# Attention output projection: start-up loads regrouped and reordered so that they overlap the reciprocal of the softmax sums

A Trainium2 kernel in raw Bass, reviewed for correctness before it was run.

## The reference

~~~python
import numpy as np
import jax
import jax.numpy as jnp
def _softmax(x, axis=-1):
    return jax.nn.softmax(x, axis=axis)
def _gelu(x):
    return jax.nn.gelu(x, approximate=True)
def _silu(x):
    return jax.nn.silu(x)
def _sigmoid(x):
    return jax.nn.sigmoid(x)
def _layernorm(x, axis=-1, eps=1e-05):
    m = jnp.mean(x, axis=axis, keepdims=True)
    v = jnp.var(x, axis=axis, keepdims=True)
    return (x - m) / jnp.sqrt(v + eps)
def _scatter_add(tgt, idx, src, axis=0):
    return tgt.at[idx].add(src)
def _segment_sum(src, seg, n):
    return jax.ops.segment_sum(src, seg, n)
kernel_name = 'mk_xattn_seq_d1_seqx_r2_4a6faf'
def setup_inputs(seed: int=0):
    np.random.seed(seed)
    _w = jnp.asarray
    def _rec_inputs():
        import jax
        import jax.numpy as jnp
        _rk = jax.random.key(seed)
        x = -1.394e-06 + 0.9999 * jax.random.normal(jax.random.fold_in(_rk, 1), (2, 2048, 512), jnp.float32)
        _lenS = 2048 - jax.random.randint(jax.random.fold_in(_rk, 7), (2,), 0, max(1, 2048 // 4) + 1, jnp.int32)
        _lenS2 = 77 - jax.random.randint(jax.random.fold_in(_rk, 8), (2,), 0, max(1, 77 // 4) + 1, jnp.int32)
        _ctx_1024P = jax.random.normal(jax.random.fold_in(_rk, 11), (2, 16, 512), jnp.float32)
        _ctx_1024c = jax.random.dirichlet(jax.random.fold_in(_rk, 511), 0.3 * jnp.ones((16,), jnp.float32), (2, 77))
        _ctx_1024t = jnp.einsum('bsk,bkd->bsd', _ctx_1024c, _ctx_1024P)
        _ctx_1024t = _ctx_1024t * jax.lax.rsqrt(jnp.mean(jnp.square(_ctx_1024t)) + 1e-12) * 0.953939
        ctx_1024 = -0.000292821 + 1.00034 * (_ctx_1024t + 0.3 * jax.random.normal(jax.random.fold_in(_rk, 611), (2, 77, 512), jnp.float32))
        return (x, ctx_1024)
    x, ctx_1024 = _rec_inputs()
    def _L0_xattn_setup():
        import jax, jax.numpy as jnp
        import numpy as np
        D, H, DFF, MD = (512, 16, 2048, 128)
        B, TS, TT = (8, 256, 256)
        EPS = 1e-06
        def _ln(x, s, b):
            m = jnp.mean(x, axis=-1, keepdims=True)
            v = jnp.mean((x - m) ** 2, axis=-1, keepdims=True)
            return (x - m) * jax.lax.rsqrt(v + EPS) * s + b
        def _rel_bias(emb, qlen, klen):
            q = jnp.arange(qlen)[:, None]
            k = jnp.arange(klen)[None, :]
            rp = k - q
            bucket = jnp.where(rp < 0, jnp.minimum(-rp, MD - 1), jnp.minimum(rp, MD - 1) + MD)
            return emb[bucket].transpose(2, 0, 1)
        def _mha(xq, xkv, w_in, b_in, w_out, b_out, bias):
            Bq, Tq, _ = xq.shape
            Tk = xkv.shape[1]
            hd = D // H
            wq, wk, wv = jnp.split(w_in, 3, axis=0)
            bq, bk, bv = jnp.split(b_in, 3, axis=0)
            q = (xq @ wq.T + bq).reshape(Bq, Tq, H, hd).transpose(0, 2, 1, 3)
            k = (xkv @ wk.T + bk).reshape(Bq, Tk, H, hd).transpose(0, 2, 1, 3)
            v = (xkv @ wv.T + bv).reshape(Bq, Tk, H, hd).transpose(0, 2, 1, 3)
            scores = jnp.einsum('bhqd,bhkd->bhqk', q, k) / jnp.sqrt(jnp.asarray(hd, xq.dtype))
            scores = scores + bias[None]
            attn = jax.nn.softmax(scores, axis=-1)
            out = jnp.einsum('bhqk,bhkd->bhqd', attn, v)
            out = out.transpose(0, 2, 1, 3).reshape(Bq, Tq, D)
            return out @ w_out.T + b_out
        key = jax.random.key(seed)
        ks = jax.random.split(key, 40)
        std = 0.02
        def n(i, shape):
            return jax.random.normal(ks[i], shape, dtype=jnp.float32) * std
        return {'src': jax.random.normal(ks[0], (B, TS, D), dtype=jnp.float32), 'tgt': jax.random.normal(ks[1], (B, TT, D), dtype=jnp.float32), 'enc_in_w': n(2, (3 * D, D)), 'enc_in_b': jnp.zeros((3 * D,)), 'enc_out_w': n(3, (D, D)), 'enc_out_b': jnp.zeros((D,)), 'enc_ff1_w': n(4, (DFF, D)), 'enc_ff1_b': jnp.zeros((DFF,)), 'enc_ff2_w': n(5, (D, DFF)), 'enc_ff2_b': jnp.zeros((D,)), 'enc_n1_s': jnp.ones((D,)), 'enc_n1_b': jnp.zeros((D,)), 'enc_n2_s': jnp.ones((D,)), 'enc_n2_b': jnp.zeros((D,)), 'enc_rel': n(6, (2 * MD, H)), 'dec_sa_in_w': n(7, (3 * D, D)), 'dec_sa_in_b': jnp.zeros((3 * D,)), 'dec_sa_out_w': n(8, (D, D)), 'dec_sa_out_b': jnp.zeros((D,)), 'dec_ca_in_w': n(9, (3 * D, D)), 'dec_ca_in_b': jnp.zeros((3 * D,)), 'dec_ca_out_w': n(10, (D, D)), 'dec_ca_out_b': jnp.zeros((D,)), 'dec_ff1_w': n(11, (DFF, D)), 'dec_ff1_b': jnp.zeros((DFF,)), 'dec_ff2_w': n(12, (D, DFF)), 'dec_ff2_b': jnp.zeros((D,)), 'dec_n1_s': jnp.ones((D,)), 'dec_n1_b': jnp.zeros((D,)), 'dec_n2_s': jnp.ones((D,)), 'dec_n2_b': jnp.zeros((D,)), 'dec_n3_s': jnp.ones((D,)), 'dec_n3_b': jnp.zeros((D,)), 'dec_rel_self': n(13, (2 * MD, H)), 'dec_rel_cross': n(14, (2 * MD, H))}
    _L0_xattn_all = _L0_xattn_setup()
    _L0_xattn_in = {k: v for k, v in _L0_xattn_all.items() if k in ('enc_in_w', 'enc_in_b', 'enc_out_w', 'enc_out_b', 'enc_ff1_w', 'enc_ff1_b', 'enc_ff2_w', 'enc_ff2_b', 'enc_n1_s', 'enc_n1_b', 'enc_n2_s', 'enc_n2_b', 'enc_rel', 'dec_sa_in_w', 'dec_sa_in_b', 'dec_sa_out_w', 'dec_sa_out_b', 'dec_ca_in_w', 'dec_ca_in_b', 'dec_ca_out_w', 'dec_ca_out_b', 'dec_ff1_w', 'dec_ff1_b', 'dec_ff2_w', 'dec_ff2_b', 'dec_n1_s', 'dec_n1_b', 'dec_n2_s', 'dec_n2_b', 'dec_n3_s', 'dec_n3_b', 'dec_rel_self', 'dec_rel_cross')}
    del _L0_xattn_all
    return {'x': x, 'ctx_1024': ctx_1024, 'L0_xattn_enc_in_w': _L0_xattn_in['enc_in_w'], 'L0_xattn_enc_in_b': _L0_xattn_in['enc_in_b'], 'L0_xattn_enc_out_w': _L0_xattn_in['enc_out_w'], 'L0_xattn_enc_out_b': _L0_xattn_in['enc_out_b'], 'L0_xattn_enc_ff1_w': _L0_xattn_in['enc_ff1_w'], 'L0_xattn_enc_ff1_b': _L0_xattn_in['enc_ff1_b'], 'L0_xattn_enc_ff2_w': _L0_xattn_in['enc_ff2_w'], 'L0_xattn_enc_ff2_b': _L0_xattn_in['enc_ff2_b'], 'L0_xattn_enc_n1_s': _L0_xattn_in['enc_n1_s'], 'L0_xattn_enc_n1_b': _L0_xattn_in['enc_n1_b'], 'L0_xattn_enc_n2_s': _L0_xattn_in['enc_n2_s'], 'L0_xattn_enc_n2_b': _L0_xattn_in['enc_n2_b'], 'L0_xattn_enc_rel': _L0_xattn_in['enc_rel'], 'L0_xattn_dec_sa_in_w': _L0_xattn_in['dec_sa_in_w'], 'L0_xattn_dec_sa_in_b': _L0_xattn_in['dec_sa_in_b'], 'L0_xattn_dec_sa_out_w': _L0_xattn_in['dec_sa_out_w'], 'L0_xattn_dec_sa_out_b': _L0_xattn_in['dec_sa_out_b'], 'L0_xattn_dec_ca_in_w': _L0_xattn_in['dec_ca_in_w'], 'L0_xattn_dec_ca_in_b': _L0_xattn_in['dec_ca_in_b'], 'L0_xattn_dec_ca_out_w': _L0_xattn_in['dec_ca_out_w'], 'L0_xattn_dec_ca_out_b': _L0_xattn_in['dec_ca_out_b'], 'L0_xattn_dec_ff1_w': _L0_xattn_in['dec_ff1_w'], 'L0_xattn_dec_ff1_b': _L0_xattn_in['dec_ff1_b'], 'L0_xattn_dec_ff2_w': _L0_xattn_in['dec_ff2_w'], 'L0_xattn_dec_ff2_b': _L0_xattn_in['dec_ff2_b'], 'L0_xattn_dec_n1_s': _L0_xattn_in['dec_n1_s'], 'L0_xattn_dec_n1_b': _L0_xattn_in['dec_n1_b'], 'L0_xattn_dec_n2_s': _L0_xattn_in['dec_n2_s'], 'L0_xattn_dec_n2_b': _L0_xattn_in['dec_n2_b'], 'L0_xattn_dec_n3_s': _L0_xattn_in['dec_n3_s'], 'L0_xattn_dec_n3_b': _L0_xattn_in['dec_n3_b'], 'L0_xattn_dec_rel_self': _L0_xattn_in['dec_rel_self'], 'L0_xattn_dec_rel_cross': _L0_xattn_in['dec_rel_cross']}
def reference(x, ctx_1024, L0_xattn_enc_in_w, L0_xattn_enc_in_b, L0_xattn_enc_out_w, L0_xattn_enc_out_b, L0_xattn_enc_ff1_w, L0_xattn_enc_ff1_b, L0_xattn_enc_ff2_w, L0_xattn_enc_ff2_b, L0_xattn_enc_n1_s, L0_xattn_enc_n1_b, L0_xattn_enc_n2_s, L0_xattn_enc_n2_b, L0_xattn_enc_rel, L0_xattn_dec_sa_in_w, L0_xattn_dec_sa_in_b, L0_xattn_dec_sa_out_w, L0_xattn_dec_sa_out_b, L0_xattn_dec_ca_in_w, L0_xattn_dec_ca_in_b, L0_xattn_dec_ca_out_w, L0_xattn_dec_ca_out_b, L0_xattn_dec_ff1_w, L0_xattn_dec_ff1_b, L0_xattn_dec_ff2_w, L0_xattn_dec_ff2_b, L0_xattn_dec_n1_s, L0_xattn_dec_n1_b, L0_xattn_dec_n2_s, L0_xattn_dec_n2_b, L0_xattn_dec_n3_s, L0_xattn_dec_n3_b, L0_xattn_dec_rel_self, L0_xattn_dec_rel_cross):
    import jax
    import jax.numpy as jnp
    def _L0_xattn_ref(src, tgt, enc_in_w, enc_in_b, enc_out_w, enc_out_b, enc_ff1_w, enc_ff1_b, enc_ff2_w, enc_ff2_b, enc_n1_s, enc_n1_b, enc_n2_s, enc_n2_b, enc_rel, dec_sa_in_w, dec_sa_in_b, dec_sa_out_w, dec_sa_out_b, dec_ca_in_w, dec_ca_in_b, dec_ca_out_w, dec_ca_out_b, dec_ff1_w, dec_ff1_b, dec_ff2_w, dec_ff2_b, dec_n1_s, dec_n1_b, dec_n2_s, dec_n2_b, dec_n3_s, dec_n3_b, dec_rel_self, dec_rel_cross):
        import jax, jax.numpy as jnp
        import numpy as np
        D, H, DFF, MD = (512, 16, 2048, 128)
        B, TS, TT = (8, 256, 256)
        EPS = 1e-06
        def _ln(x, s, b):
            m = jnp.mean(x, axis=-1, keepdims=True)
            v = jnp.mean((x - m) ** 2, axis=-1, keepdims=True)
            return (x - m) * jax.lax.rsqrt(v + EPS) * s + b
        def _rel_bias(emb, qlen, klen):
            q = jnp.arange(qlen)[:, None]
            k = jnp.arange(klen)[None, :]
            rp = k - q
            bucket = jnp.where(rp < 0, jnp.minimum(-rp, MD - 1), jnp.minimum(rp, MD - 1) + MD)
            return emb[bucket].transpose(2, 0, 1)
        def _mha(xq, xkv, w_in, b_in, w_out, b_out, bias):
            Bq, Tq, _ = xq.shape
            Tk = xkv.shape[1]
            hd = D // H
            wq, wk, wv = jnp.split(w_in, 3, axis=0)
            bq, bk, bv = jnp.split(b_in, 3, axis=0)
            q = (xq @ wq.T + bq).reshape(Bq, Tq, H, hd).transpose(0, 2, 1, 3)
            k = (xkv @ wk.T + bk).reshape(Bq, Tk, H, hd).transpose(0, 2, 1, 3)
            v = (xkv @ wv.T + bv).reshape(Bq, Tk, H, hd).transpose(0, 2, 1, 3)
            scores = jnp.einsum('bhqd,bhkd->bhqk', q, k) / jnp.sqrt(jnp.asarray(hd, xq.dtype))
            scores = scores + bias[None]
            attn = jax.nn.softmax(scores, axis=-1)
            out = jnp.einsum('bhqk,bhkd->bhqd', attn, v)
            out = out.transpose(0, 2, 1, 3).reshape(Bq, Tq, D)
            return out @ w_out.T + b_out
        Ts, Tt = (src.shape[1], tgt.shape[1])
        eb = _rel_bias(enc_rel, Ts, Ts)
        x = src
        x = x + _mha(_ln(x, enc_n1_s, enc_n1_b), _ln(x, enc_n1_s, enc_n1_b), enc_in_w, enc_in_b, enc_out_w, enc_out_b, eb)
        h = _ln(x, enc_n2_s, enc_n2_b)
        x = x + (jax.nn.relu(h @ enc_ff1_w.T + enc_ff1_b) @ enc_ff2_w.T + enc_ff2_b)
        memory = x
        causal = jnp.where(jnp.arange(Tt)[None, :] > jnp.arange(Tt)[:, None], -jnp.inf, 0.0)
        sb = _rel_bias(dec_rel_self, Tt, Tt) + causal[None]
        cb = _rel_bias(dec_rel_cross, Tt, Ts)
        y = tgt
        yn = _ln(y, dec_n1_s, dec_n1_b)
        y = y + _mha(yn, yn, dec_sa_in_w, dec_sa_in_b, dec_sa_out_w, dec_sa_out_b, sb)
        y = y + _mha(_ln(y, dec_n2_s, dec_n2_b), memory, dec_ca_in_w, dec_ca_in_b, dec_ca_out_w, dec_ca_out_b, cb)
        h = _ln(y, dec_n3_s, dec_n3_b)
        y = y + (jax.nn.relu(h @ dec_ff1_w.T + dec_ff1_b) @ dec_ff2_w.T + dec_ff2_b)
        return y
    x = _L0_xattn_ref(ctx_1024, x, L0_xattn_enc_in_w, L0_xattn_enc_in_b, L0_xattn_enc_out_w, L0_xattn_enc_out_b, L0_xattn_enc_ff1_w, L0_xattn_enc_ff1_b, L0_xattn_enc_ff2_w, L0_xattn_enc_ff2_b, L0_xattn_enc_n1_s, L0_xattn_enc_n1_b, L0_xattn_enc_n2_s, L0_xattn_enc_n2_b, L0_xattn_enc_rel, L0_xattn_dec_sa_in_w, L0_xattn_dec_sa_in_b, L0_xattn_dec_sa_out_w, L0_xattn_dec_sa_out_b, L0_xattn_dec_ca_in_w, L0_xattn_dec_ca_in_b, L0_xattn_dec_ca_out_w, L0_xattn_dec_ca_out_b, L0_xattn_dec_ff1_w, L0_xattn_dec_ff1_b, L0_xattn_dec_ff2_w, L0_xattn_dec_ff2_b, L0_xattn_dec_n1_s, L0_xattn_dec_n1_b, L0_xattn_dec_n2_s, L0_xattn_dec_n2_b, L0_xattn_dec_n3_s, L0_xattn_dec_n3_b, L0_xattn_dec_rel_self, L0_xattn_dec_rel_cross)
    return x
_drawn_inputs = setup_inputs
def setup_inputs(seed=0):
    import zlib
    import numpy as np
    out = dict(_drawn_inputs(seed))
    spreads = {'L0_xattn_enc_in_b': (0.0, 0.8),
     'L0_xattn_enc_out_b': (0.0, 0.428),
     'L0_xattn_enc_ff1_b': (0.0, 0.8),
     'L0_xattn_enc_ff2_b': (0.0, 0.388),
     'L0_xattn_enc_n1_s': (1.0, 0.6),
     'L0_xattn_enc_n1_b': (0.0, 0.8),
     'L0_xattn_enc_n2_s': (1.0, 0.6),
     'L0_xattn_enc_n2_b': (0.0, 0.8),
     'L0_xattn_dec_sa_in_b': (0.0, 0.1),
     'L0_xattn_dec_sa_out_b': (0.0, 0.1),
     'L0_xattn_dec_ca_in_b': (0.0, 0.1),
     'L0_xattn_dec_ca_out_b': (0.0, 0.1),
     'L0_xattn_dec_ff1_b': (0.0, 0.1),
     'L0_xattn_dec_ff2_b': (0.0, 0.1),
     'L0_xattn_dec_n1_s': (1.0, 0.6),
     'L0_xattn_dec_n1_b': (0.0, 0.404),
     'L0_xattn_dec_n2_s': (1.0, 0.6),
     'L0_xattn_dec_n2_b': (0.0, 2.0),
     'L0_xattn_dec_n3_s': (1.0, 0.2),
     'L0_xattn_dec_n3_b': (0.0, 0.322)}
    factors = {'L0_xattn_enc_rel': 200.0, 'L0_xattn_dec_rel_self': 64.0, 'L0_xattn_dec_rel_cross': 200.0}
    for name, (base, spread) in spreads.items():
        noise = np.random.default_rng([zlib.crc32(name.encode()), seed]).standard_normal(out[name].shape)
        drawn = base * np.exp(spread * noise) if base else spread * noise
        out[name] = jnp.asarray(drawn.astype(out[name].dtype))
    for name, factor in factors.items():
        out[name] = (out[name] * factor).astype(out[name].dtype)
    return out
~~~

## The kernel before

This version passed the check below.

Parts that the change does not touch are left out, as marked.

~~~python
from contextlib import ExitStack
import concourse.bass as bass
from concourse import mybir
F32 = mybir.dt.float32
F32R = mybir.dt.float32r
ALU = mybir.AluOpType
ACT = mybir.ActivationFunctionType
AX_X = mybir.AxisListType.X
P = 128
B, T, S, D, H, DFF = 2, 2048, 77, 512, 16, 2048
HD = D // H
KC = D // P
FC = DFF // P
TOK = B * T
GW = 512
NG = TOK // GW
GB = T // GW
TT = GW // P
HC = P // HD
NPAIR = H // 2
KB = T // P
SP = S + 1
VW = HD + 1
QK = 3 * HD + 1
SCALE = float(HD) ** -0.5
EPS = 1e-6
NEG = -1.0e30
GL = 384
SE = B * S
class Core:
# ... lines 31 to 46 left out
    def sb(self, name, shape, dt=F32):
        return self.scopes[-1][0].enter_context(self.nc.sbuf_tensor(name, shape, dt))
    def ps(self, name, shape):
        return self.scopes[-1][0].enter_context(self.nc.psum_tensor(name, shape, F32))
    def sem(self, name):
        self.scopes[-1][2].append(self.scopes[-1][0].enter_context(self.nc.semaphore(name)))
# ... lines 53 to 55 left out
    def block(self):
        return self.scopes[-1][1].enter_context(self.nc.Block())
def raw(ap):
    return ap.bitcast(F32)
def product(pe, out, terms):
    n = 3 * len(terms)
# ... lines 62 to 70 left out
def encoder(k, io, dr, ident, identr):
    nc = k.nc
    with k:
# ... lines 74 to 80 left out
        vrow = k.sb("enc_vrow", [S, 2, D])
        bias = k.sb("enc_bias", [S, HC, KC, S])
        G = k.sb("rel_rows", [H, 5, GL])
        far_sa = k.sb("rel_far_sa", [H, 1])
# ... lines 85 to 96 left out
        rden = k.sb("enc_rden", [S, H])
        prT = k.sb("enc_prT", [S, HC, KC, S])
        oT = k.sb("enc_oT", [P, KC, B, S])
        x1 = k.sb("enc_x1", [P, KC, SE])
# ... lines 101 to 110 left out
        BO = BQK + 2 * KC
        BF1 = BO + KC
        BF2 = BF1 + FC
        BCK = BF2 + KC
        UNITS = ([("mean", 0), ("var", 0)] + [("qk", m) for m in range(2 * KC)] + [("v", b) for b in range(B)]
# ... lines 116 to 123 left out
        def _(sp):
# ... lines 125 to 127 left out
            sp.dma_start(wqkv[:], io["enc_wqkv"]).then_inc(s["wqkv"], 16)
            sp.dma_start(vrow[:], io["enc_vrow"].partition_broadcast(S)).then_inc(s["vrow"], 16)
            sp.dma_start(wo[:], io["enc_wo"]).then_inc(s["wo"], 16)
            sp.dma_start(wff1[:], io["enc_wff1"]).then_inc(s["wff1"], 16)
            sp.dma_start(wff2[:], io["enc_wff2"]).then_inc(s["wff2"], 16)
            sp.dma_start(wkv[:], io["enc_wkv"]).then_inc(s["wkv"], 16)
            sp.wait_ge(s["g"], 2)
            sp.dma_start(dr["rows"].ap(), G[:]).then_inc(s["gs"], 16)
            sp.wait_ge(s["gs"], 16)
            W = 5 * GL
            sp.dma_start(dr["en_B"].ap(), bass.AP(dr["rows"], 4 * GL + S - 1, [[W, H], [-1, S], [1, S]])).then_inc(s["gs"], 16)
            sp.wait_ge(s["gs"], 32)
            for j in range(HC):
                sp.dma_start(bias[:, j, :, :],
                             dr["en_B"].ap().rearrange("(c j) p k -> j p c k", j=HC)[j]).then_inc(s["bias"], 16)
            sp.dma_start(dr["sa_T"].ap(), bass.AP(dr["rows"], P - 1, [[W, H], [-1, P], [1, 2 * P]])).then_inc(s["gx"], 16)
            sp.dma_start(dr["sa_U"].ap(), bass.AP(dr["rows"], GL + P - 1, [[W, H], [-1, P], [1, 2 * P]])).then_inc(s["gx"], 16)
            sp.dma_start(dr["ca_T"].ap(), bass.AP(dr["rows"], 2 * GL + S - 1, [[W, H], [-1, S], [1, 2 * P]])).then_inc(s["gx"], 16)
            sp.dma_start(dr["ca_U"].ap(), bass.AP(dr["rows"], 3 * GL + 2 * P - 1, [[W, H], [-1, 2 * P], [1, S]])).then_inc(s["gx"], 16)
            sp.wait_ge(s["cl"], KC)
            for b in range(B):
                for hl, t in enumerate((ckh, ckl)):
                    sp.dma_start(dr["ck"].ap()[b, hl].rearrange("(c p) t -> p c t", p=P),
                                 raw(t[:, :, b * S:(b + 1) * S])).then_inc(s["out"], 16)
            sp.wait_ge(s["cv"], B)
            for b in range(B):
                sp.dma_start(dr["cv"].ap()[:, b].rearrange("a p e -> p a e"),
                             cv[:, b].rearrange("p (a h) e -> p a (h e)", a=NPAIR)).then_inc(s["out"], 16)
            sp.wait_ge(s["gx"], 64)
# ... lines 157 to 164 left out
        def _(pe):
# ... lines 166 to 174 left out
            for n, (kind, m) in enumerate(UNITS):
# ... lines 176 to 193 left out
                elif kind == "att":
# ... lines 195 to 197 left out
                    else:
                        pe.wait_ge(s["ptc"], HC * m)
                    for j in range(HC):
                        rows = slice(j * HD, (j + 1) * HD)
                        for c in range(KC):
                            last = pe.matmul(head[j][0:S, c, 0:S], qk[rows, c, m * S:(m + 1) * S],
                                             qk[rows, KC + c, m * S:(m + 1) * S], start=True, stop=True)
                    last.then_inc(s["st"], 1)
                    pe.wait_ge(s["nrm"], m + 1)
                    for j in range(HC):
                        for c in range(KC):
                            last = pe.transpose(head[j][0:S, c, 0:S], sc[:, j * KC + c, :], ident[0:S, 0:S])
                    last.then_inc(s["pt"], 1)
                    pe.wait_ge(s["ptc"], HC * (m + 1))
                    pe.wait_ge(s["v"], B)
                    for j in range(HC):
                        for c in range(KC):
                            h = c * HC + j
                            last = pe.matmul(out[j * HD:(j + 1) * HD, c * S:(c + 1) * S],
                                             v[:, m, h * HD:(h + 1) * HD], prT[:, j, c, :], start=True, stop=True)
                elif kind == "o":
                    pe.wait_ge(s["wo"], 16)
# ... lines 220 to 253 left out
        def _(dve):
            dve.memset(ones[:], 1.0 / D).then_inc(s["ones"], 1)
            dve.memset(cv[:, :, :, HD:VW], 1.0).then_inc(s["one"], 1)
            dve.wait_ge(s["grow"], 16)
            dve.tensor_copy(far_sa[:], G[:, 0, 2 * P + P - 2:2 * P + P - 1]).then_inc(s["gx0"], 1)
# ... lines 259 to 268 left out
            for n, (kind, m) in enumerate(UNITS):
# ... lines 270 to 298 left out
                elif kind == "att":
                    dve.wait_ge(s["st"], m + 1)
                    dve.wait_ge(s["bias"], 16 * HC)
                    for j in range(HC):
                        dve.scalar_tensor_tensor(sc[:, j * KC:(j + 1) * KC, :], head[j][0:S, :, 0:S], SCALE,
                                                 bias[:, j, :, :], ALU.mult, ALU.add).then_inc(s["sc"], 1)
                    dve.wait_ge(s["sc"], HC * (m + 1))
                    dve.tensor_reduce(mx[:], sc[:], AX_X, ALU.max).then_inc(s["mx"], 1)
                    dve.wait_ge(s["mx"], m + 1)
# ... lines 308 to 316 left out
                    dve.wait_ge(s["pt"], m + 1)
                    for j in range(HC):
                        dve.tensor_copy(prT[:, j, :, :], head[j][0:S, :, 0:S]).then_inc(s["ptc"], 1)
                    ready(n)
# ... lines 321 to 341 left out
                else:
                    ready(n)
                    dve.wait_ge(s["one"], 1)
                    dve.tensor_tensor(cv[:, m, :, 0:HD], out[0:S, :].rearrange("p (h d) -> p h d", h=H),
                                      vrow[:, 1, :].rearrange("p (h d) -> p h d", h=H), ALU.add).then_inc(s["cv"], 1)
class SplitWeights:
# ... lines 348 to 453 left out
def decoder_qkv(k, io, dr, ident):
    nc = k.nc
    NM = 2 * KC + TT
    with k:
        wh = k.sb("qkv_wh", [P, KC, 3 * D], F32R)
        wl = k.sb("qkv_wl", [P, KC, 3 * D], F32R)
        W = SplitWeights(k, "qkv_w", [(io["sa_wqkv"][:, c], wh[:, c, :], wl[:, c, :]) for c in range(KC)], 3 * D)
        lncols = k.sb("qkv_lncols", [P, 2, KC])
        bcol = k.sb("qkv_bcol", [P, 2 * KC])
        bvrow = k.sb("qkv_bvrow", [P, D])
        x = k.sb("qkv_x", [P, 2, TT, D])
        qst = k.sb("qkv_qst", [P, 4, 2, GW], F32R)
        vst = k.sb("qkv_vst", [P, 2, NPAIR, TT, 2, VW])
        ring = [k.ps(f"qkv_ring{i}", [P, GW]) for i in range(4)]
        norm = Norm(k, "ln1", lncols, ident)
        s = k.sems("qkv", "cols x0 x1 mm hi ev one q0 q1 q2 q3 v0 v1")
        block = k.block()
        @block.sync
        def _(sp):
# ... lines 473 to 475 left out
            load_x(Step(0, 0))
            sp.dma_start(lncols[:], io["ln1"]).then_inc(s["cols"], 16)
            sp.dma_start(bcol[:], io["sa_bqk"]).then_inc(s["cols"], 16)
            sp.dma_start(bvrow[:], io["sa_bv"].partition_broadcast(P)).then_inc(s["cols"], 16)
            for n in range(KC):
                W.load(sp, n)
# ... lines 482 to 521 left out
        def _(act):
# ... lines 523 to 525 left out
            def slot(g, left):
                if left:
                    norm.root(act, g + 1)
                for m in range(2 * KC):
# ... lines 530 to 533 left out
                    act.activation(qst[:, m % 4, 0, :], ring[m % 4][:], ACT.Identity,
                                   bias=bcol[:, m:m + 1]).then_inc(s["hi"], 1)
            run(act, NG, slot)
        @block.vector
        def _(dve):
            dve.memset(vst[:, :, :, :, :, HD:VW].rearrange("p a b c d e -> p (a b c d e)"), 1.0).then_inc(s["one"], 1)
            dve.wait_ge(s["x0"], 16)
            norm.normalise(dve, Step(0, 0), x[:, 0])
# ... lines 542 to 546 left out
            def slot(g, left):
# ... lines 548 to 550 left out
                for m in range(NM):
# ... lines 552 to 554 left out
                    if m < 2 * KC:
                        dve.wait_ge(s["hi"], 2 * KC * g + m + 1)
                        dve.scalar_tensor_tensor(qst[:, m % 4, 1, :], out[:], bcol[:, m:m + 1],
                                                 raw(qst[:, m % 4, 0, :]), ALU.add, ALU.subtract).then_inc(s["ev"], 1)
                    else:
                        i = m - 2 * KC
                        dve.wait_ge(s["mm"], NM * g + m + 1)
                        if i == 0:
                            waits(dve, s[f"v{g.par}"], 16 * g.uses)
                        dve.tensor_tensor(vst[:, g.par, :, i, :, 0:HD], out[:].rearrange("p (a h d) -> p a h d", a=NPAIR, h=2),
                                          bvrow[:].rearrange("p (a h d) -> p a h d", a=NPAIR, h=2), ALU.add)\
                           .then_inc(s["ev"], 1)
# ... lines 567 to 595 left out
TURN = (None, None)
TURN_AFTER = 2
# ... lines 598 to 619 left out
def attention(k, name, dr, ident, identr, causal, weights):
    nc = k.nc
    N = NPAIR * B
    nbuf, ahead = (2, 1) if causal else (4, 2)
    unroll = nbuf
    KR = P if causal else S
    NK = T if causal else SP
    NKB = KB if causal else 1
    units, msteps = units_of(causal), max_steps_of(causal)
    opens = [min(u for u in range(len(units)) if units[u][0] == g) for g in range(GB)]
    NU, NM = len(units), len(msteps)
# ... lines 631 to 633 left out
    NCH = max(r[3] for _, r in msteps if r) + 1
    near = [u for u in range(NU) if units[u][3]]
    NB = len(near)
# ... lines 637 to 639 left out
    NW = NM - 1
# ... lines 641 to 646 left out
    with k:
# ... lines 648 to 665 left out
        def _(sp):
            def load(n):
                pair, b = place(n)
                waits(sp, s["av"], NU * n - (nbuf - 1) * NU + 1)
                to, done = n.par, s[f"in{n.par}"]
                q, kk = dr["qk"][0], dr["qk"][1] if causal else dr["ck"].ap()[b]
                rows = pair.cols(2 * HD)
                if causal:
                    heads = pair.cols(2)
                    sp.dma_start(raw(ub[to][:]), dr["sa_U"].ap()[heads].rearrange("h p j -> p h j")).then_inc(done, 16)
                for part_n, half in enumerate(halves):
                    if part_n:
# ... lines 678 to 680 left out
                    for part_, hl in enumerate((0, 0, 1)):
                        sp.dma_start(raw(qs[to][part_ * HD:(part_ + 1) * HD, :, half]),
                                     q[hl, rows, tok].rearrange("(h d) t -> d h t", d=HD)).then_inc(done, 16)
                    for part_, hl in enumerate((0, 1, 0)):
                        sp.dma_start(raw(ks[to][part_ * HD:(part_ + 1) * HD, :, cols]),
                                     kk[hl, rows, keys].rearrange("(h d) t -> d h t", d=HD)).then_inc(done, 16)
                heads = pair.cols(2)
                if causal:
                    sp.dma_start(vs[to][:].rearrange("p k h e -> p k (h e)"),
                                 dr["v"][pair.cols(1), :, b * KB:(b + 1) * KB, :].rearrange("a p k e -> (a p) k e"))\
                      .then_inc(done, 16)
                    sp.dma_start(tb[to][:], dr["sa_T"].ap()[heads].rearrange("h p j -> p h j")).then_inc(done, 16)
                else:
                    sp.dma_start(vs[to][:].rearrange("p k h e -> p k (h e)"),
                                 dr["cv"].ap()[pair.cols(1), b:b + 1].rearrange("a k p e -> (a p) k e")).then_inc(done, 16)
                    sp.dma_start(tb[to][:], dr["ca_T"].ap()[heads].rearrange("h p j -> p h j")).then_inc(done, 16)
                    for i in range(2):
                        sp.dma_start(raw(ub[to][:, i, :, 0:S]), dr["ca_U"].ap()[heads][i].rearrange("(a p) j -> p a j", p=P))\
                          .then_inc(done, 16)
            def store(n, g):
# ... lines 701 to 707 left out
            def row(n, half):
                sp.wait_ge(s["red"], NM * n + turns[half] + 2)
                for h in range(2):
                    sp.dma_start(raw(qs[n.par][3 * HD:QK, h, half * T // 2:(half + 1) * T // 2]),
                                 raw(neg[h * KB // 2:(h + 1) * KB // 2, half])).then_inc(s[f"row{half}"], 16)
            for n in range(ahead):
# ... lines 714 to 740 left out
        def _(pe):
            for name_ in ("exp", "av", "out", "red"):
                pe.sem_inc(s[name_], 1)
            def max_step(n, a):
# ... lines 745 to 756 left out
                for c0, h, qb, k0, w, bias in mms:
                    last = pe.matmul(out[:, c0:c0 + w], qs[n.par][0:3 * HD, h, qb * P:(qb + 1) * P],
                                     ks[n.par][0:3 * HD, h, k0:k0 + w], start=True, stop=bias is None)
                    if bias:
                        b0, u0, bw = bias
# ... lines 762 to 807 left out
                    if u in near:
                        act.wait_ge(s["bias"], NB * n + near.index(u) + 1)
                    else:
                        act.wait_ge(s["scores"], NU * n + u + 1)
                    waits(act, s["av"], NU * n + u)
                    act.activation(pr[:, u % 2, :, 0:w], st[u % 2][0:KR, :, 0:w], ACT.Exp,
                                   scale=SCALE).then_inc(s["exp"], 1)
            run(act, N, slot, unroll, nbuf)
        @block.vector
        def _(dve):
            for t in ks:
                dve.memset(raw(t[3 * HD:QK]), 1.0).then_inc(s["init"], 1)
            dve.memset(part[:], NEG).then_inc(s["init"], 1)
            if not causal:
                for t, u_ in zip(ks, ub):
                    dve.memset(raw(t[0:3 * HD, :, S:SP]), 0.0).then_inc(s["init"], 1)
                    dve.memset(raw(u_[:, :, :, S:SP]), 0.0).then_inc(s["init"], 1)
            for t in ov:
                dve.memset(t[:], 0.0).then_inc(s["init"], 1)
            for t in mp:
                dve.memset(t[:], 0.0).then_inc(s["init"], 1)
            dve.wait_ge(s["init"], inits)
            def reduce(n, a):
                _, red = msteps[a]
                dve.wait_ge(s["chunk"], NM * n + a + 1)
                if a in turns:
                    half = turns.index(a)
                    waits(dve, s[f"row{half}"], 32 * n)
                    dve.tensor_scalar(neg[:, half], mp[a % 2][0:KB, 0:P], -1.0, None, ALU.mult).then_inc(s["red"], 1)
                    return
                w, h, qb, chunk = red
                if a == 0:
                    waits(dve, s["max"], 2 * n)
                if causal:
                    dve.tensor_reduce(part[:, h, qb, chunk:chunk + 1], mp[a % 2][:, 0:w], AX_X, ALU.max)\
                       .then_inc(s["red"], 1)
                else:
                    dve.tensor_reduce(part[:, :, qb:qb + 2, 0], mp[a % 2][:].rearrange("p (h i k) -> p h i k", h=2, i=2)[:, :, :, 0:w],
                                      AX_X, ALU.max).then_inc(s["red"], 1)
                if a in last_of:
                    half = last_of.index(a)
                    dve.wait_ge(s["red"], NM * n + a + 2)
                    dve.tensor_reduce(rmax[:, half].rearrange("p (h b) -> p h b", h=2),
                                      part[:, :, half * KB // 2:(half + 1) * KB // 2, :], AX_X, ALU.max)\
                       .then_inc(s["max"], 1)
            def bias(n, u):
                _, _, _, w, t0 = units[u]
                if w:
                    dve.wait_ge(s["scores"], NU * n + u + 1)
                    tile = st[u % 2][0:KR, :, 0:w]
                    dve.tensor_tensor(tile, tile, tb[n.par][:, :, t0:t0 + w], ALU.add).then_inc(s["bias"], 1)
            def empty(n, u):
                if u in ends:
                    g = ends[u]
                    dve.wait_ge(s["av"], NU * n + u + 2)
                    waits(dve, s[f"st{g % 2}"], (32 * GB // 2) * n + 32 * (g // 2))
                    dve.tensor_copy(osb[:, g % 2, :], ov[g % 2][:]).then_inc(s["out"], 1)
            for n in range(ahead):
                for a in range(NM - (n == ahead - 1)):
                    reduce(Step(0, n, unroll, nbuf), a)
            bias(Step(0, 0, unroll, nbuf), 0)
            def slot(n, left):
                for u in range(NU):
                    if u + 1 < NU:
                        bias(n, u + 1)
                    elif left:
                        bias(n + 1, 0)
                    if u:
                        empty(n, u - 1)
                    for d, a in steps_at.get(u, ()):
                        if left >= d:
                            reduce(n + d, a)
                empty(n, NU - 1)
            run(dve, N, slot, unroll, nbuf)
def attention_out(k, name, io, dr, ident, w, src, dst, wq):
    nc = k.nc
    wo_h, wo_l = w
    with k:
        ot = k.sb(f"{name}o_ot", [P, 2, KC, GW])
        rb = k.sb(f"{name}o_rb", [P, 2, KC, GW])
        oh = k.sb(f"{name}o_oh", [P, 2, KC, GW], F32R)
        ol = k.sb(f"{name}o_ol", [P, 2, KC, GW], F32R)
        y = k.sb(f"{name}o_y", [P, 2, TT, D])
        sums = k.sb(f"{name}o_sums", [P, B * T * H // P])
        inv = k.sb(f"{name}o_inv", [P, B * T * H // P])
        brow = k.sb(f"{name}o_brow", [P, D])
        ops = [k.ps(f"{name}_ops{i}", [P, GW]) for i in range(4)]
        s = k.sems(f"{name}_out", "cols sums inv invst o0 o1 y0 y1 mul hi lo mm biased y st0 st1")
        if wq:
            lncols = k.sb(f"{name}o_lncols", [P, 2, KC])
            bcol = k.sb(f"{name}o_bcol", [P, KC])
            qst = k.sb(f"{name}o_qst", [P, 2, 2, GW], F32R)
            qps = [k.ps(f"{name}_qps{i}", [P, GW]) for i in range(2)]
            norm = Norm(k, f"{name}_ln", lncols, ident)
            sq = k.sems(f"{name}q", "mm hi ev held q0 q1")
        block = k.block()
        ncol = 48 if wq else 16
        @block.sync
        def _(sp):
            E = T * B // P * H
            for h in range(H):
                sp.dma_start(sums[h * P // H:(h + 1) * P // H],
                             dr["o"][h, HD].rearrange("(e t) -> e t", t=E)).then_inc(s["sums"], 16)
            sp.dma_start(brow[:], io[f"{name}_bo"].partition_broadcast(P)).then_inc(s["cols"], 16)
            if wq:
                sp.dma_start(lncols[:], io["ln2"]).then_inc(s["cols"], 16)
                sp.dma_start(bcol[:], io["ca_bq"]).then_inc(s["cols"], 16)
            sp.wait_ge(s["inv"], 1)
            sp.dma_start(dr["inv"].ap().rearrange("h (e t) -> (h e) t", t=E), inv[:]).then_inc(s["invst"], 16)
            sp.wait_ge(s["invst"], 16)
            def load_o(g):
                waits(sp, s["lo"], KC * g - KC)
                for j in range(HC):
                    sp.dma_start(ot[j * HD:(j + 1) * HD, g.par],
                                 dr["o"].rearrange("(c j) d t -> j d c t", j=HC)[j, 0:HD, :, g.cols(GW)]).then_inc(s[f"o{g.par}"], 16)
                    sp.dma_start(rb[j * HD:(j + 1) * HD, g.par],
                                 dr["inv"].ap().rearrange("(c j) t -> j c t", j=HC)[j, :, g.cols(GW)].partition_broadcast(HD))\
                      .then_inc(s[f"o{g.par}"], 16)
            def load_y(g):
                waits(sp, s[f"st{g.par}"], 16 * g.uses)
                if wq:
                    waits(sp, norm.s["normed"], TT * g - TT)
                sp.dma_start(y[:, g.par], src[:, g.cols(TT), :]).then_inc(s[f"y{g.par}"], 16)
            for g in range(2):
                load_o(Step(0, g))
                load_y(Step(0, g))
            def store_y(g):
                sp.wait_ge(s["y"], TT * g + TT)
                sp.dma_start(dst[:, g.cols(TT), :], y[:, g.par]).then_inc(s[f"st{g.par}"], 16)
            store_y(Step(0, 0))
            def slot(g, left):
                if left >= 2:
                    load_o(g + 2)
                if left >= 1:
                    store_y(g + 1)
                if left >= 2:
                    load_y(g + 2)
                if wq:
                    for m in range(KC):
                        sp.wait_ge(sq["ev"], KC * g + m + 2)
                        sp.sem_inc(sq["held"], 1)
                        sp.dma_start(dr["qk"][0][:, m * P:(m + 1) * P, g.cols(GW)].rearrange("l p t -> p l t"),
                                     raw(qst[:, m % 2])).then_inc(sq[f"q{m % 2}"], 16)
            run(sp, NG, slot)
            for i in range(2):
                sp.wait_ge(s[f"st{i}"], 16 * NG // 2)
                if wq:
                    sp.wait_ge(sq[f"q{i}"], 16 * NG * KC // 2)
        @block.gpsimd
        def _(pool):
            pool.wait_ge(s["cols"], ncol)
            def slot(g, left):
                pool.wait_ge(s[f"y{g.par}"], 16 * g.uses + 16)
                for i in range(TT):
                    pool.tensor_tensor(y[:, g.par, i, :], y[:, g.par, i, :], brow[:], ALU.add).then_inc(s["biased"], 1)
            run(pool, NG, slot)
        @block.tensor
        def _(pe):
            if wq:
                norm.start(pe)
                pe.sem_inc(sq["ev"], 1)
            def project(g):
                waits(pe, s["y"], TT * g)
                for i in range(TT):
                    t = slice(i * P, (i + 1) * P)
                    if i == 0:
                        pe.wait_ge(s["lo"], KC * g + KC)
                    product(pe, ops[i][:], [((oh[:, g.par, c, t], ol[:, g.par, c, t]), (wo_h[:, c, :], wo_l[:, c, :]))
                                            for c in range(KC)]).then_inc(s["mm"], 1)
            project(Step(0, 0))
            if wq:
                norm.transpose(pe, Step(0, 0))
            def slot(g, left):
                if left:
                    project(g + 1)
                if wq:
                    norm.wait_ready(pe, g)
                    for m in range(KC):
                        waits(pe, sq["ev"], KC * g + m)
                        cols = slice(m * P, (m + 1) * P)
                        product(pe, qps[m % 2][:], [((wq[0][:, c, cols], wq[1][:, c, cols]), norm.pair(g.par, c))
                                                    for c in range(KC)]).then_inc(sq["mm"], 1)
                    if left:
                        norm.transpose(pe, g + 1)
            run(pe, NG, slot)
        @block.scalar
        def _(act):
            act.wait_ge(s["cols"], ncol)
            def high(g):
                for c in range(KC):
                    act.wait_ge(s["mul"], KC * g + c + 1)
                    if c == 0:
                        waits(act, s["mm"], TT * g - TT)
                    act.activation(oh[:, g.par, c, :], ot[:, g.par, c, :], ACT.Copy).then_inc(s["hi"], 1)
            high(Step(0, 0))
            high(Step(0, 1))
            if wq:
                norm.root(act, Step(0, 0))
                norm.scale(act, Step(0, 0), 0, (sq["mm"], 0))
            def slot(g, left):
                if wq and left:
                    norm.root(act, g + 1)
                if wq:
                    for m in range(KC):
                        act.wait_ge(sq["mm"], KC * g + m + 1)
                        waits(act, sq[f"q{m % 2}"], 32 * g + 16 * (m // 2))
                        act.activation(qst[:, m % 2, 0, :], qps[m % 2][:], ACT.Identity,
                                       bias=bcol[:, m:m + 1]).then_inc(sq["hi"], 1)
                if left >= 2:
                    high(g + 2)
                if wq and left:
                    norm.scale(act, g + 1, 1 - g.par, (sq["mm"], KC * g))
            run(act, NG, slot)
        @block.vector
        def _(dve):
            dve.wait_ge(s["sums"], 16 * H)
            dve.reciprocal(inv[:], sums[:]).then_inc(s["inv"], 1)
            dve.wait_ge(s["cols"], ncol)
            def divide(g):
                dve.wait_ge(s[f"o{g.par}"], 128 * g.uses + 128)
                for c in range(KC):
                    dve.tensor_tensor(ot[:, g.par, c, :], ot[:, g.par, c, :], rb[:, g.par, c, :], ALU.mult)\
                       .then_inc(s["mul"], 1)
                for c in range(KC):
                    dve.wait_ge(s["hi"], KC * g + c + 1)
                    dve.tensor_tensor(ol[:, g.par, c, :], ot[:, g.par, c, :], raw(oh[:, g.par, c, :]), ALU.subtract)\
                       .then_inc(s["lo"], 1)
            def residual(g):
                for i in range(TT):
                    dve.wait_ge(s["mm"], TT * g + i + 1)
                    dve.wait_ge(s["biased"], TT * g + i + 1)
                    dve.tensor_tensor(y[:, g.par, i, :], ops[i][:], y[:, g.par, i, :], ALU.add).then_inc(s["y"], 1)
                if wq:
                    dve.wait_ge(s["y"], TT * g + TT)
                    norm.normalise(dve, g, y[:, g.par])
            divide(Step(0, 0))
            divide(Step(0, 1))
            residual(Step(0, 0))
            if wq:
                norm.low(dve, Step(0, 0), 0)
            def slot(g, left):
                if left:
                    residual(g + 1)
                if wq:
                    for m in range(KC):
                        dve.wait_ge(sq["hi"], KC * g + m + 1)
                        dve.scalar_tensor_tensor(qst[:, m % 2, 1, :], qps[m % 2][:], bcol[:, m:m + 1],
                                                 raw(qst[:, m % 2, 0, :]), ALU.add, ALU.subtract).then_inc(sq["ev"], 1)
                if left >= 2:
                    divide(g + 2)
                if wq and left:
                    norm.low(dve, g + 1, 1 - g.par)
            run(dve, NG, slot)
def feed_forward(k, io, dr, ident, w1, w2, W2, src):
    nc = k.nc
    with k:
        lncols = k.sb("ff_lncols", [P, 2, KC])
        b1 = k.sb("ff_b1", [P, FC])
        b2 = k.sb("ff_b2", [P, D])
        y = k.sb("ff_y", [P, 2, TT, D])
        hf = k.sb("ff_hf", [P, 2, GW])
        hh = k.sb("ff_hh", [P, 2, GW], F32R)
        hl = k.sb("ff_hl", [P, 2, GW], F32R)
        fps = [k.ps(f"ff_f{i}", [P, GW]) for i in range(2)]
        ops = [k.ps(f"ff_o{i}", [P, D]) for i in range(4)]
        norm = Norm(k, "ff_ln", lncols, ident)
        s = k.sems("ff", "cols y0 y1 mm relu hi lo used biased y st0 st1")
        block = k.block()
        @block.sync
        def _(sp):
            def load_y(g):
                waits(sp, s[f"st{g.par}"], 16 * g.uses)
                sp.dma_start(y[:, g.par], src[:, g.cols(TT), :]).then_inc(s[f"y{g.par}"], 16)
            load_y(Step(0, 0))
            sp.dma_start(lncols[:], io["ln3"]).then_inc(s["cols"], 16)
            sp.dma_start(b1[:], io["ff_b1"]).then_inc(s["cols"], 16)
            sp.dma_start(b2[:], io["ff_b2"].partition_broadcast(P)).then_inc(s["cols"], 16)
            def slot(g, left):
                if left:
                    load_y(g + 1)
                sp.wait_ge(s["y"], TT * g + TT)
                sp.dma_start(io["out"][:, g.cols(TT), :], y[:, g.par]).then_inc(s[f"st{g.par}"], 16)
            run(sp, NG, slot)
            for i in range(2):
                sp.wait_ge(s[f"st{i}"], 16 * NG // 2)
        @block.gpsimd
        def _(pool):
            for n in range(len(W2.jobs)):
                W2.load(pool, n)
                if n:
                    W2.split(pool, n - 1)
            W2.split(pool, len(W2.jobs) - 1)
            pool.wait_ge(s["cols"], 48)
            def slot(g, left):
                pool.wait_ge(norm.s["normed"], TT * g + TT)
                for i in range(TT):
                    pool.tensor_tensor(y[:, g.par, i, :], y[:, g.par, i, :], b2[:], ALU.add).then_inc(s["biased"], 1)
            run(pool, NG, slot)
        @block.tensor
        def _(pe):
            norm.start(pe)
            for name in ("relu", "lo", "used"):
                pe.sem_inc(s[name], 1)
            def first(g, f):
                if f == 0:
                    norm.wait_ready(pe, g)
                waits(pe, s["relu"], FC * g + f)
                cols = slice(f * P, (f + 1) * P)
                product(pe, fps[f % 2][:], [((w1[0][:, c, cols], w1[1][:, c, cols]), norm.pair(g.par, c))
                                            for c in range(KC)]).then_inc(s["mm"], 1)
            def second(g, f):
                if f == 0:
                    waits(pe, s["y"], TT * g)
                pe.wait_ge(s["lo"], FC * g + f + 2)
                for i in range(TT):
                    t = slice(i * P, (i + 1) * P)
                    for n, (a, b) in enumerate(((hh, w2[0]), (hh, w2[1]), (hl, w2[0]))):
                        last = pe.matmul(ops[i][:], a[:, f % 2, t], b[:, f, :],
                                         start=(f == 0 and n == 0), stop=(f == FC - 1 and n == 2))
                last.then_inc(s["used"], 1)
            norm.transpose(pe, Step(0, 0))
            first(Step(0, 0), 0)
            def slot(g, left):
                for f in range(FC):
                    if f + 1 < FC:
                        first(g, f + 1)
                    elif left:
                        first(g + 1, 0)
                    if f == 4 and left:
                        norm.transpose(pe, g + 1)
                    if isinstance(g.n, int) and g.n == 0:
                        pe.wait_ge(W2.s["lo"], 2 * f + 2)
                    second(g, f)
            run(pe, NG, slot)
        @block.scalar
        def _(act):
            act.wait_ge(s["cols"], 48)
            norm.root(act, Step(0, 0))
            norm.scale(act, Step(0, 0), 0, (s["mm"], 0))
# ... lines 1147 to 1180 left out
def transformer(nc, io):
    k = Core(nc)
    scratch = lambda name, shape: nc.dram_tensor(f"scratch_{name}", shape, F32, kind="Internal")
# ... lines 1184 to 1186 left out
    dr = {
# ... lines 1188 to 1190 left out
        "ck": scratch("ck", (B, 2, D, S)), "cv": scratch("cv", (NPAIR, B, S, 2 * VW)),
        "qk": (q.ap(), kk.ap()), "v": scratch("v", (NPAIR, P, B * KB, 2 * VW)).ap(),
        "o": o.ap(), "inv": scratch("inv", (H, TOK)),
    }
    with k:
# ... lines 1196 to 1199 left out
        with k:
            wo = [k.sb(f"sa_wo{i}", [P, KC, D], F32R) for i in range(2)]
            wq = [k.sb(f"ca_wq{i}", [P, KC, D], F32R) for i in range(2)]
            split = SplitWeights(k, "out_w", [(io[n][:, c], w[0][:, c, :], w[1][:, c, :])
                                              for n, w in (("sa_wo", wo), ("ca_wq", wq)) for c in range(KC)], D)
            attention(k, "sa", dr, ident, identr, True, split)
            attention_out(k, "sa", io, dr, ident, wo, io["x"], y1.ap(), wq)
        with k:
            w1 = [k.sb(f"ff_w1_{i}", [P, KC, DFF], F32R) for i in range(2)]
            with k:
# ... lines 1210 to 1215 left out
                attention(k, "ca", dr, ident, identr, False, split)
                attention_out(k, "ca", io, dr, ident, wo, y1.ap(), y2.ap(), None)
            with k:
                w2 = [k.sb(f"ff_w2_{i}", [P, FC, D], F32R) for i in range(2)]
                jobs = [(io["ff_w2"][:, f, h:h + D // 2], w2[0][:, f, h:h + D // 2], w2[1][:, f, h:h + D // 2])
                        for f in range(FC) for h in range(0, D, D // 2)]
                split = SplitWeights(k, "ff_w", jobs, D // 2)
                feed_forward(k, io, dr, ident, w1, w2, split, y2.ap())
def kernel(**inputs):
    import numpy as np
# ... lines 1226 to 1243 left out
    arrays = {
# ... lines 1245 to 1261 left out
        "ca_wq": contraction_major(a["dec_ca_in_w"][:D]),
        "ca_bq": column(ca_b[:D]),
        "ca_wo": contraction_major(a["dec_ca_out_w"]),
        "ca_bo": a["dec_ca_out_b"],
# ... lines 1266 to 1274 left out
    io = {n: nc.dram_tensor(f"in_{n}", v.shape, mybir.dt.from_np(v.dtype), kind="ExternalInput").ap()
          for n, v in arrays.items()}
    io["out"] = nc.dram_tensor("out_y", (P, NG * TT, D), F32, kind="ExternalOutput").ap()
# ... lines 1278 to 1281 left out
~~~

## The change

The change shortens the start of `attention_out`. The softmax denominators arrive in one strided DMA over all heads instead of one DMA per head, and the first attention outputs are fetched while the reciprocal and its round trip through DRAM are under way. `load_o` is split so that only the part that needs the inverses, `load_inv`, waits for `invst`. The waits on the constant columns in the scalar and vector streams move down to just before the normalisation work that follows the first groups.

~~~diff
--- before.py
+++ after.py
@@ -904,41 +904,46 @@
         ncol = 48 if wq else 16
         @block.sync
         def _(sp):
             E = T * B // P * H
-            for h in range(H):
-                sp.dma_start(sums[h * P // H:(h + 1) * P // H],
-                             dr["o"][h, HD].rearrange("(e t) -> e t", t=E)).then_inc(s["sums"], 16)
-            sp.dma_start(brow[:], io[f"{name}_bo"].partition_broadcast(P)).then_inc(s["cols"], 16)
-            if wq:
-                sp.dma_start(lncols[:], io["ln2"]).then_inc(s["cols"], 16)
-                sp.dma_start(bcol[:], io["ca_bq"]).then_inc(s["cols"], 16)
-            sp.wait_ge(s["inv"], 1)
-            sp.dma_start(dr["inv"].ap().rearrange("h (e t) -> (h e) t", t=E), inv[:]).then_inc(s["invst"], 16)
-            sp.wait_ge(s["invst"], 16)
+            sp.dma_start(sums[:],
+                         dr["o"][:, HD, :].rearrange("h (e t) -> h e t", t=E)).then_inc(s["sums"], 16)
             def load_o(g):
                 waits(sp, s["lo"], KC * g - KC)
                 for j in range(HC):
                     sp.dma_start(ot[j * HD:(j + 1) * HD, g.par],
                                  dr["o"].rearrange("(c j) d t -> j d c t", j=HC)[j, 0:HD, :, g.cols(GW)]).then_inc(s[f"o{g.par}"], 16)
+            def load_inv(g):
+                for j in range(HC):
                     sp.dma_start(rb[j * HD:(j + 1) * HD, g.par],
                                  dr["inv"].ap().rearrange("(c j) t -> j c t", j=HC)[j, :, g.cols(GW)].partition_broadcast(HD))\
                       .then_inc(s[f"o{g.par}"], 16)
             def load_y(g):
                 waits(sp, s[f"st{g.par}"], 16 * g.uses)
                 if wq:
                     waits(sp, norm.s["normed"], TT * g - TT)
                 sp.dma_start(y[:, g.par], src[:, g.cols(TT), :]).then_inc(s[f"y{g.par}"], 16)
+            load_o(Step(0, 0))
+            sp.dma_start(brow[:], io[f"{name}_bo"].partition_broadcast(P)).then_inc(s["cols"], 16)
+            if wq:
+                sp.dma_start(lncols[:], io["ln2"]).then_inc(s["cols"], 16)
+                sp.dma_start(bcol[:], io["ca_bq"]).then_inc(s["cols"], 16)
+            sp.wait_ge(s["inv"], 1)
+            sp.dma_start(dr["inv"].ap().rearrange("h (e t) -> (h e) t", t=E), inv[:]).then_inc(s["invst"], 16)
+            load_y(Step(0, 0))
+            load_o(Step(0, 1))
+            sp.wait_ge(s["invst"], 16)
             for g in range(2):
-                load_o(Step(0, g))
-                load_y(Step(0, g))
+                load_inv(Step(0, g))
+            load_y(Step(0, 1))
             def store_y(g):
                 sp.wait_ge(s["y"], TT * g + TT)
                 sp.dma_start(dst[:, g.cols(TT), :], y[:, g.par]).then_inc(s[f"st{g.par}"], 16)
             store_y(Step(0, 0))
             def slot(g, left):
                 if left >= 2:
                     load_o(g + 2)
+                    load_inv(g + 2)
                 if left >= 1:
                     store_y(g + 1)
                 if left >= 2:
                     load_y(g + 2)
@@ -991,17 +996,17 @@
                         norm.transpose(pe, g + 1)
             run(pe, NG, slot)
         @block.scalar
         def _(act):
-            act.wait_ge(s["cols"], ncol)
             def high(g):
                 for c in range(KC):
                     act.wait_ge(s["mul"], KC * g + c + 1)
                     if c == 0:
                         waits(act, s["mm"], TT * g - TT)
                     act.activation(oh[:, g.par, c, :], ot[:, g.par, c, :], ACT.Copy).then_inc(s["hi"], 1)
             high(Step(0, 0))
             high(Step(0, 1))
+            act.wait_ge(s["cols"], ncol)
             if wq:
                 norm.root(act, Step(0, 0))
                 norm.scale(act, Step(0, 0), 0, (sq["mm"], 0))
             def slot(g, left):
@@ -1021,9 +1026,8 @@
         @block.vector
         def _(dve):
             dve.wait_ge(s["sums"], 16 * H)
             dve.reciprocal(inv[:], sums[:]).then_inc(s["inv"], 1)
-            dve.wait_ge(s["cols"], ncol)
             def divide(g):
                 dve.wait_ge(s[f"o{g.par}"], 128 * g.uses + 128)
                 for c in range(KC):
                     dve.tensor_tensor(ot[:, g.par, c, :], ot[:, g.par, c, :], rb[:, g.par, c, :], ALU.mult)\
@@ -1042,8 +1046,9 @@
                     norm.normalise(dve, g, y[:, g.par])
             divide(Step(0, 0))
             divide(Step(0, 1))
             residual(Step(0, 0))
+            dve.wait_ge(s["cols"], ncol)
             if wq:
                 norm.low(dve, Step(0, 0), 0)
             def slot(g, left):
                 if left:
~~~

## The check

The check is the build for the chip, then a run in the instruction-level simulator with its race detector on. The run must end, and the outputs must be finite and agree with the reference within bounds. The ways it can end:

A. it passes
B. a data race: two accesses to the same memory (SBUF, PSUM or DRAM) that nothing orders, a PSUM bank conflict among them
C. a semaphore race: a wait that different increments can meet, or an increment or clear that is not ordered with a wait and can change what the wait sees
D. deadlock or hang: instructions wait on each other for ever, whether the build finds the cycle, the simulator stops, or the run times out
E. NaN or inf turns up in an output or on the way
F. wrong values: finite, but they differ from the reference by more than the check allows
G. a read of memory that was never written or still holds another tile's data, or an access out of bounds
H. the build refuses the kernel: no space, an operand or instruction that the hardware rules do not allow, or a check of the builder such as low-precision accumulation
I. the chip stops the program with an error

## The review, before the run

**Softmax sums (least trusted place).** The writer is now a single DMA, `sp.dma_start(sums[:], dr["o"][:, HD, :].rearrange("h (e t) -> h e t", t=E)).then_inc(s["sums"], 16)`. The reader is `dve.reciprocal(inv[:], sums[:])`, ordered by `dve.wait_ge(s["sums"], 16 * H)`.

With `H = 16` the wait asks for 256. The old loop issued 16 DMAs of +16, which made exactly 256. The new code issues one DMA of +16, and nothing else in the function increments `sums`. The Trainium skill's DMA page says a DMA's completion count reaches its full increment once all its data has landed, so the semaphore stops at 16. The vector-side line is unchanged context in the diff.

The consequences follow from there:
- The vector engine never issues the reciprocal, so `inv` stays 0.
- SP stops at `sp.wait_ge(s["inv"], 1)`, so the inverse store, `load_y` and `load_inv` are never issued.
- ACT stops in `high` on `s["mul"]`, and PE stops in `project` on `s["lo"]`.
- Pool gets past `cols`, which was queued before the `inv` wait, and stops on `y0`.

No engine can move. This happens in the first call, `attention_out(k, "sa", ...)`.

**Shape of that DMA.** E = 4096/128·16 = 512, so `sums` is [128, 512] and the source is [16, 8, 512]. The element counts agree, and row h·8+e receives the same data as before. The head stride does not merge with e, so the source stays three-dimensional. Unequal shapes are already accepted elsewhere: the `row` DMA in `attention` moves [8, 128] into [1, 1024]. A build refusal is possible but unlikely.

**`o0`/`o1` counts.** `load_o` gives 4·16 and `load_inv` gives 4·16, so each group still adds 128. This matches `128 * g.uses + 128`, a full total that cannot be met without both halves.

**Reuse of `ot` and `rb`.** For g+2, `load_o` waits for `lo` ≥ KC·(g+2) − KC, which covers every subtraction through group g. `load_inv` follows it in the SP stream, and the multiplies that read `rb` precede those subtractions. Safe.

**`inv` through DRAM.** `load_inv` is issued only after `sp.wait_ge(s["invst"], 16)`. The early `load_o` reads only rows `0:HD` of `dr["o"]`, which this function never writes. Safe.

**`y` loads.** The first two loads have no prior store to wait for, and `store_y(Step(0, 0))` still waits on `s["y"]`. Moving them is harmless.

**Moved `cols` waits.** `high` and `divide` use no constants. `residual` waits on `biased`, which Pool raises only after `pool.wait_ge(s["cols"], ncol)`, so normalisation on the vector engine is ordered through Pool. ACT waits before `norm.root`, and the vector engine waits before `norm.low`. The `cols` DMAs still total 48 or 16 and are issued before the `inv` wait, so these waits form no cycle.

**PSUM, dtypes and numerics.** The `ops` and `qps` banks, their guards and all arithmetic are unchanged. Nothing new can produce NaN or an uninitialised read before the stall. The reordered DMAs ahead of the stall write separate tiles (`sums`, `ot`, `brow`, `lncols`, `bcol`), so no race appears first.

Setting the vector wait to 16 would match the single DMA.

Chances: A 1%, B 1%, C 1%, D 91%, E 0.5%, F 0.5%, G 1%, H 3.5%, I 0.5%.

Forecast: D

## The result

The version deadlocked.

~~~text
DeadlockException: Deadlock detected!
simulate(): machine quiescent with 68 timeline(s) still parked — deadlock:
  core 0 I-10639: parked on SemWait { wait: SyncWait { sync_type: semaphore, id: 208, ant_name: Some("sa_out_mul"), wait_mode: sem_ge_imm, wait_value: Some(1), wait_reg: None }, receive_overhead_ns: 8 }
  core 0 I-10641: parked on DeviceAcquire { device: Engine { engine: Activation, component: WAIT_STAGE }, role: OTHER, parts: DeviceParts { mask: 65535, mode: 0 } }
  core 0 I-10643: parked on DeviceAcquire { device: Engine { engine: Activation, component: WAIT_STAGE }, role: OTHER, parts: DeviceParts { mask: 65535, mode: 0 } }
  core 0 I-10645: parked on DeviceAcquire { device: Engine { engine: Activation, component: WAIT_STAGE }, role: OTHER, parts: DeviceParts { mask: 65535, mode: 0 } }
  core 0 I-10647: parked on DeviceAcquire { device: Engine { engine: Activation, component: WAIT_STAGE }, role: OTHER, parts: DeviceParts { mask: 65535, mode: 0 } }
  core 0 I-10649: parked on DeviceAcquire { device: Engine { engine: Activation, component: WAIT_STAGE }, role: OTHER, parts: DeviceParts { mask: 65535, mode: 0 } }
  core 0 I-10651: parked on DeviceAcquire { device: Engine { engine: Activation, component: WAIT_STAGE }, role: OTHER, parts: DeviceParts { mask: 65535, mode: 0 } }
  core 0 I-10653: parked on DeviceAcquire { device: Engine { engine: Activation, component: WAIT_STAGE }, role: OTHER, parts: DeviceParts { mask: 65535, mode: 0 } }
  core 0 I-10655: parked on DeviceAcquire { device: Engine { engine: Activation, component: WAIT_STAGE }, role: OTHER, parts: DeviceParts { mask: 65535, mode: 0 } }
  core 0 I-10954: parked on SemWait { wait: SyncWait { sync_type: semaphore, id: 201, ant_name: Some("sa_out_sums"), wait_mode: sem_ge_imm, wait_value: Some(256), wait_reg: None }, receive_overhead_ns: 7 }
  core 0 I-10956: parked on DeviceAcquire { device: Engine { engine: DVE, component: WAIT_STAGE }, role: OTHER, parts: DeviceParts { mask: 65535, mode: 0 } }
  core 0 I-10957: parked on DeviceAcquire { device: Engine { engine: DVE, component: WAIT_STAGE }, role: OTHER, parts: DeviceParts { mask: 65535, mode: 0 } }
  core 0 I-10958: parked on DeviceAcquire { device: Engine { engine: DVE, component: WAIT_STAGE }, role: OTHER, parts: DeviceParts { mask: 65535, mode: 0 } }
  core 0 I-10959: parked on DeviceAcquire { device: Engine { engine: DVE, component: WAIT_STAGE }, role: OTHER, parts: DeviceParts { mask: 65535, mode: 0 } }
[cut]
~~~

## The repair

A later version passed the same check. Against the failing version:

~~~diff
--- before.py
+++ after.py
@@ -1019,19 +1019,19 @@
                         act.activation(qst[:, m % 2, 0, :], qps[m % 2][:], ACT.Identity,
                                        bias=bcol[:, m:m + 1]).then_inc(sq["hi"], 1)
                 if left >= 2:
                     high(g + 2)
                 if wq and left:
                     norm.scale(act, g + 1, 1 - g.par, (sq["mm"], KC * g))
             run(act, NG, slot)
         @block.vector
         def _(dve):
-            dve.wait_ge(s["sums"], 16 * H)
+            dve.wait_ge(s["sums"], 16)
             dve.reciprocal(inv[:], sums[:]).then_inc(s["inv"], 1)
             def divide(g):
                 dve.wait_ge(s[f"o{g.par}"], 128 * g.uses + 128)
                 for c in range(KC):
                     dve.tensor_tensor(ot[:, g.par, c, :], ot[:, g.par, c, :], rb[:, g.par, c, :], ALU.mult)\
                        .then_inc(s["mul"], 1)
                 for c in range(KC):
                     dve.wait_ge(s["hi"], KC * g + c + 1)
                     dve.tensor_tensor(ol[:, g.par, c, :], ot[:, g.par, c, :], raw(oh[:, g.par, c, :]), ALU.subtract)\
~~~

## Why

**The fault.** The change replaces a loop of DMAs with one DMA and leaves the wait sized for the loop. The old sync stream issued one DMA per head under `for h in range(H):`, each ending in `.then_inc(s["sums"], 16)`. With `H = 16` that made 16 · 16 = 256. The new stream issues a single `sp.dma_start(sums[:], ...)`, which adds 16. No other line in `attention_out` increments `sums`. The vector stream still opens with `dve.wait_ge(s["sums"], 16 * H)`, which asks for 256, so the count stops 240 short.

**Code order.**
- Sync: the `sums` DMA, `load_o(Step(0, 0))`, the DMAs for the constants, then `sp.wait_ge(s["inv"], 1)`. Behind that wait stand the store of `inv`, both `load_y` calls and both `load_inv` calls.
- Vector: the `sums` wait comes first. Behind it stand `dve.reciprocal(...)`, which raises `inv`, and then `divide`, which raises `mul`.
- Scalar: the first wait is in `high(Step(0, 0))` and needs `mul` ≥ 1.

The DMA that should satisfy the vector engine stands ahead of every wait in the sync block, so it is not held back. It finishes and has nothing more to add. The root is therefore a count that cannot be reached, not a cycle at the first wait. The sync engine then waits for `inv` and the scalar engine for `mul`; both increments stand behind the vector engine's wait.

**The message.** It shows two links of this chain. I-10954 is parked on `sa_out_sums` with `wait_value: Some(256)`, which is `16 * H`. I-10639 is parked on `sa_out_mul` with `wait_value: Some(1)`. The value KC·g + c + 1 equals 1 only at g = 0, c = 0, which is the first trip of `high(Step(0, 0))`. The lines parked on `WAIT_STAGE` of Activation and DVE are on the same two engines. The prefix `sa_out` places the stall in the first call of `attention_out`. The simulator found it when the machine went quiescent, not the build.

**The repair.** One line changes: `dve.wait_ge(s["sums"], 16)`. This is a cure and does not merely quiet the check. The Trainium skill's page "DMA: Bandwidth & Descriptors" says that the full 16 means all the data of a DMA has landed, and one DMA is now all that fills `sums`. The reciprocal therefore still waits for the whole tile.

The rest of the change has nothing to do with the hang. The split into `load_o` and `load_inv`, the new order of the loads and the moved `cols` waits all remain in the repaired version, which passed. That run also shows that the single strided DMA brings the right data to the right rows and that the reordering brings in no race the detector reports.

**What is not settled.** The message is cut, so the waits of the sync, tensor and GpSimd engines are not seen. Their places are read from the code. The second call, `attention_out(k, "ca", ...)`, has the same lines and would stop in the same way if it were reached. No run shows that for the failing version.

## On a chip

The program would hang on a chip as well, because the increments really fall short: one DMA adds 16 and the wait asks for 256. The Trainium skill's page "Debugging Trainium Hangs" lists an unsatisfiable set of semaphore waits among the usual causes of a hang, which shows as an execution timeout. This rests on the code and that page; no run on a chip is shown.

## The review in hindsight

The review named the right letter and cause. The deciding step was to count increments against the wait after the loop had gone: "With `H = 16` the wait asks for 256", set against a single DMA of +16 and the remark that "nothing else in the function increments `sums`". The tool printed that same 256 for `sa_out_sums`.

It then followed the stall through the streams. Of those steps the message confirms the scalar engine's wait on `mul`. The stops it gave for SP, PE and Pool fit the code but lie in the part of the message that is cut.

The places it held safe included the paired `o0`/`o1` counts of 128, the reuse of `ot` and `rb` and the moved `cols` waits; a build refusal over the shape of the merged DMA it called possible but unlikely. All are unchanged in the version that passed. Its proposed correction, "Setting the vector wait to 16", is the line of the repair.

## What to carry to other kernels

When several DMAs are merged into one, or one is split, recount every semaphore they raise and compare the new total with each wait on it, including waits in another engine's stream that the diff shows only as context. One DMA with `.then_inc(sem, 16)` adds 16 whatever amount it moves, so where that increment is kept, a wait written as 16 times a loop count must change together with the loop. After that, check that the new wait still stands for the whole transfer: the full 16 must come from that DMA, and another DMA in flight on the same semaphore could fill the count early.
